# A change to a kernel

A Trainium2 kernel in raw Bass. Each change is traced through the code before it is run; then its result is given, and at the end why.

## The inputs

From the reference program:

~~~python
kernel_name = 'mk_vit_tower_postln_d2_tok_img768_r4_a0de96'
~~~

The reference program's inputs, by name, type and shape:

~~~text
x: float32 [64, 3, 96, 96]
L0_tok_ln_weight: float32 [3840]
L0_tok_ln_bias: float32 [3840]
L0_tok_proj_weight: float32 [192, 3840]
L0_tok_proj_bias: float32 [192]
L0_attn_dw_w: float32 [192, 1, 9]
L0_attn_pw_w: float32 [12, 16, 16]
L0_attn_pw_b: float32 [192]
L0_attn_ak_w: float32 [12, 9, 16]
L0_attn_ak_b: float32 [108]
L0_attn_pt_w: float32 [192, 192]
L0_attn_pt_b: float32 [192]
L0_ffn_gate_w: float32 [8, 192]
L0_ffn_w1: float32 [8, 512, 192]
L0_ffn_w2: float32 [8, 192, 512]
L0_ffn_w3: float32 [8, 512, 192]
L0_ffn_ws1: float32 [512, 192]
L0_ffn_ws2: float32 [192, 512]
L0_ffn_ws3: float32 [512, 192]
L1_attn_w_qkv: float32 [2304, 192]
L1_attn_w_out: float32 [192, 768]
L1_attn_b_out: float32 [192]
L1_attn_scale: float32 [12]
L1_ffn_ln_gamma: float32 [192]
L1_ffn_ln_beta: float32 [192]
L1_ffn_router_w: float32 [192, 8]
L1_ffn_w1: float32 [8, 192, 768]
L1_ffn_w2: float32 [8, 768, 192]
~~~

## The kernel

This version passes the check below. Parts that the changes do not touch are left out, as marked.

~~~python
import numpy as np
from contextlib import ExitStack
import concourse.bass as bass
# ... lines 4 to 9 stand in the diff
AX = mybir.AxisListType.X
P = 128
B, C, IMG, PATCH = 64, 3, 96, 16
GRID = IMG // PATCH
L = GRID * GRID
T = B * L
NT = T // P
D = 192
DB = D - P
WS = 256.0
SHIFTS = 5
PD = PATCH * PATCH * SHIFTS * C
CLASSES = ((5, 294), (5, 294), (4, 168), (3, 12), (1, 192))
KR = sum(n for _, n in CLASSES)
KC, NK = 120, KR // 120
EPS = 1e-5
H, K, IPG = 12, 9, 16
PAD = (K - 1) // 2
NTP = NT + 2 * PAD
HT = NT // 2
HTP = HT + 2 * PAD
HA = P // IPG
E = 8
HID0, HID1 = 512, 768
H1, DH = 12, 64
# ... lines 35 to 43 stand in the diff
ROW = D + 2
AHEAD = 2
class Chain:
    def __init__(self, eng, sem):
        self.eng, self.sem, self.n = eng, sem, 0
    def link(self, ins):
        self.n += 1
        ins.then_inc(self.sem, 1)
        self.eng.wait_ge(self.sem, self.n)
def rows(ap, n):
    return ap.rearrange("(a n) -> a n", a=1).to_broadcast([n, ap.shape[0]])
def five(nc, out, xh, xl, ah, al, b):
    nc.tensor.matmul(out, xh[:, 0], ah, start=True, stop=False)
    nc.tensor.matmul(out, xl[:, 0], ah, start=False, stop=False)
    nc.tensor.matmul(out, xh[:, 0], al, start=False, stop=False)
    nc.tensor.matmul(out, xh[:, 1], b, start=False, stop=False)
    return nc.tensor.matmul(out, xl[0:DB, 1], b[0:DB], start=False, stop=True)
def five_t(nc, out, ah, al, b, xh, xl):
    nc.tensor.matmul(out, ah, xh[:, 0], start=True, stop=False)
    nc.tensor.matmul(out, ah, xl[:, 0], start=False, stop=False)
    nc.tensor.matmul(out, al, xh[:, 0], start=False, stop=False)
    nc.tensor.matmul(out, b, xh[:, 1], start=False, stop=False)
    return nc.tensor.matmul(out, b[0:DB], xl[0:DB, 1], start=False, stop=True)
# ... lines 67 to 80 left out
def pipelined(eng, n, r, *stages):
    lead = max(a for a, _ in stages)
    def peeled(i):
        for a, f in stages:
            if 0 <= i + a < n:
                f(i + a, (i + a) % r, (i + a) // r)
    for i in range(-lead, 0):
        peeled(i)
    with eng.Fori(0, (n - lead) // r) as q:
        for u in range(r):
            for a, f in stages:
                f(r * q + u + a, (u + a) % r, q + (u + a) // r)
    for i in range((n - lead) // r * r, n):
        peeled(i)
def scope(nc, ctx, tag):
    sb = lambda n, s, d=F32: ctx.enter_context(nc.sbuf_tensor(tag + n, s, d))
    ps = lambda n, s, d=F32: ctx.enter_context(nc.psum_tensor(tag + n, s, d))
    def sem(n):
        SPENT.append(nc.alloc_semaphore(tag + n))
        return SPENT[-1]
    return sb, ps, sem
def patch_projection(nc, dr, h, ident):
    ctx = ExitStack()
    with ctx:
        sb, pst, sem = scope(nc, ctx, "pp_")
        x = [sb(f"x{u}", [P, KR]) for u in range(2)]
        xh, xl = sb("xh", [KC, 2, NK, P], F16), sb("xl", [KC, 2, NK, P], F16)
# ... lines 108 to 115 left out
        colsum, bias = sb("colsum", [P, D]), sb("bias", [P, D])
# ... lines 117 to 123 left out
        w_in, small_in = sem("w_in"), sem("small_in")
        x_in = [sem(f"x_in{u}") for u in range(2)]
        link = sem("link")
        ones_set, wsum_done, sums_done, centred, w_hi, w_ready = (
            sem(n) for n in ("ones_set", "wsum_done", "sums_done", "centred", "w_hi", "w_ready"))
        x_transposed, x_counted, hi_done, lo_done, xs_free, mm_done, acc_free = (
            sem(n) for n in ("x_transposed", "x_counted", "hi_done", "lo_done", "xs_free", "mm_done", "acc_free"))
        var_done, std_done = sem("var_done"), sem("std_done")
        block = ctx.enter_context(nc.Block())
        @block.sync
        def _(sp):
            sp.dma_start(wl[:], dr["tok_w"]).then_inc(w_in, 16)
            for u in range(2):
                sp.dma_start(x[u][:], dr["x"][u]).then_inc(x_in[u], 16)
            def load(t, u, i):
                sp.wait_ge(x_transposed, t + 1)
                sp.wait_ge(x_counted, t + 1)
                sp.dma_start(x[u][:], dr["x"][t + 2]).then_inc(x_in[u], 16)
# ... lines 142 to 146 left out
        def _(act):
            act.sem_inc(acc_free, AHEAD)
            for dst, name in ((lnw, "tok_lnw"), (lnb, "tok_lnb"), (negmult, "tok_negmult")):
                act.dma_start(dst[:], dr[name]).then_inc(small_in, 16)
            act.dma_start(pbias[:], dr["tok_b"].rearrange("(a n) -> a n", a=1)).then_inc(small_in, 16)
            act.dma_start(cw[:], rows(dr["tok_class"], P)).then_inc(small_in, 16)
            act.wait_ge(centred, 1)
            nc.scalar.activation(wh[:], wsum[:], ACT.Copy, scale=WS).then_inc(w_hi, 1)
            def split_hi(t, u, i):
                act.wait_ge(x_transposed, t + 1)
                act.wait_ge(mm_done, t + 1)
                nc.scalar.activation(xh[:, u], xt[u][:].rearrange("p (k q) -> p k q", k=NK), ACT.Copy).then_inc(hi_done, 1)
            def evacuate(t, u, i):
                act.wait_ge(mm_done, t + 1 + AHEAD)
                nc.scalar.activation(h[:, t, 0:D], acc[u][:, 0:D], ACT.Copy, scale=1.0 / WS).then_inc(acc_free, 1)
            skewed(act, NT, split_hi, evacuate)
            act.wait_ge(var_done, 1)
            nc.scalar.activation(rstd[:], rstd[:], ACT.Sqrt).then_inc(std_done, 1)
        @block.vector
        def _(dve):
            ch = Chain(dve, link)
            dve.sem_inc(lo_done, AHEAD)
            dve.wait_ge(w_in, 16)
            dve.wait_ge(small_in, 80)
# ... lines 171 to 186 left out
            ins.then_inc(centred, 1)
            dve.wait_ge(w_hi, 1)
            nc.vector.scalar_tensor_tensor(wlo[:], wsum[:], WS, wh[:], ALU.mult, ALU.subtract).then_inc(w_ready, 1)
            def count(t, u, i):
                dve.wait_ge(x_in[u], 16 * (i + 1))
                at = 0
# ... lines 193 to 198 left out
                nc.vector.tensor_tensor(xl[:, u], xt[u][:].rearrange("p (k q) -> p k q", k=NK), xh[:, u],
                                        ALU.subtract).then_inc(lo_done, 1)
            pairs(dve, NT, count)
            dve.wait_ge(lo_done, NT + AHEAD)
# ... lines 203 to 206 left out
            nc.vector.tensor_scalar(rstd[:], mv[:, :, 1], EPS, None, ALU.add).then_inc(var_done, 1)
            dve.wait_ge(std_done, 1)
            dve.wait_ge(acc_free, NT + AHEAD)
# ... lines 210 to 213 left out
        def _(pe):
            pe.sem_inc(mm_done, AHEAD)
# ... lines 216 to 222 left out
            def transpose(t, u, i):
                pe.wait_ge(x_in[u], 16 * (i + 1))
                pe.wait_ge(lo_done, t + 1)
                for k in range(NK):
                    ins = nc.tensor.transpose(xt[u][:, k * P:(k + 1) * P], x[u][:, k * KC:(k + 1) * KC], ident[:])
                ins.then_inc(x_transposed, 1)
            def project(t, u, i):
                pe.wait_ge(lo_done, t + 1 + AHEAD)
# ... lines 231 to 237 left out
def normalise(nc, z, h, xh, xl, ident16, tag, affine=None):
    ctx = ExitStack()
    with ctx:
        sb, pst, sem = scope(nc, ctx, tag)
# ... lines 242 to 245 left out
        link, var_done, std_done, h_done, hi_done, lo_done, t_done, t_used, gb_in = (
            sem(n) for n in ("link", "var_done", "std_done", "h_done", "hi_done", "lo_done", "t_done", "t_used", "gb_in"))
# ... lines 248 to 296 left out
            def transpose(t, u, i):
                pe.wait_ge(t_used, t + 1)
                for n, s in enumerate((sh, sh, sl, sl)):
                    ins = nc.tensor.transpose(ts[u][:, n, :], s[:, t, (n % 2) * P:(n % 2 + 1) * P], ident16[:])
                ins.then_inc(t_done, 1)
            pairs(pe, NT, transpose)
def dynamic_convolution(nc, dr, h, xh, xl):
    ctx = ExitStack()
    with ctx:
        sb, pst, sem = scope(nc, ctx, "dc_")
# ... lines 307 to 314 left out
        mx, rs = sb("mx", [P, NT * H]), sb("rs", [P, NT * H])
# ... lines 316 to 319 left out
        pv = [pst(f"pv{u}", [P, 512]) for u in range(2)]
        w_in, bias_in, w_hi, w_ready, link, plink = (sem(n) for n in ("w_in", "bias_in", "w_hi", "w_ready", "link", "plink"))
        x_ready, edges, conv_done, pw_done, ca_done, c_hi, c_lo = (
            sem(n) for n in ("x_ready", "edges", "conv_done", "pw_done", "ca_done", "c_hi", "c_lo"))
        k_done, k_out, v_done, v_out, centred, exp_done, halo, prod_done, prod_used = (
# ... lines 325 to 382 left out
        def _(dve):
# ... lines 384 to 389 left out
            def values(t, u, i):
                dve.wait_ge(v_done, t + 1)
                nc.vector.scalar_tensor_tensor(v[:, PAD + t, :], pv[u][:, 0:D], 1.0 / WS, ptb[:], ALU.mult, ALU.add).then_inc(v_out, 1)
# ... lines 393 to 425 left out
        def _(pe):
            pe.wait_ge(w_ready, 1)
            def values(t, u, i):
                pe.wait_ge(v_out, t + 1)
                five(nc, pv[u][:, 0:D], xh[:, :, t, :], xl[:, :, t, :], wh[:, O_PT:O_PT + D], wl[:, O_PT:O_PT + D],
                     wh[:, O_PT + D:]).then_inc(v_done, 1)
# ... lines 432 to 451 left out
def experts(nc, dr, x, h, xh, xl, idents, slots, sums, tag, hid, gated, shared):
    ident, tri, ones16 = idents
# ... lines 454 to 462 left out
    with ctx:
        sb, pst, sem = scope(nc, ctx, tag)
# ... lines 465 to 484 left out
        ph = [[pst(f"ph{u}{k}", [P, 512]) for k in range(2)] for u in range(2)]
        px = pst("px", [P, 512])
        pt = pst("pt", [P, nm * P])
        py = pst("py", [P, 512])
        w_in = [sem(f"w_in{u}") for u in range(2)]
        (w_split, w_hi, r_in, r_hi, r_ready, l_done, l_out, link, centred, exp_done, both_done, rank_done, consts_in) = (
            sem(n) for n in ("w_split", "w_hi", "r_in", "r_hi", "r_ready", "l_done", "l_out", "link", "centred", "exp_done",
                             "both_done", "rank_done", "consts_in"))
        fill_set, filled, rows_copied, rows_marked, routed, scattered, sums_in, y_seen = (
            sem(n) for n in ("fill_set", "filled", "rows_copied", "rows_marked", "routed", "scattered", "sums_in", "y_seen"))
        h_done, g_done, t_done, y_done = (sem(n) for n in ("h_done", "g_done", "t_done", "y_done"))
# ... lines 496 to 500 left out
        def _(sp):
# ... lines 502 to 513 left out
            def load(n, u, q):
                at = bass.ds(n * P, P)
# ... lines 516 to 549 left out
        def _(act):
# ... lines 551 to 567 left out
            def rows_hi(n, u, q):
                act.wait_ge(xt_done, n + 1)
                act.wait_ge(h_done, NS + n + 1)
                nc.scalar.activation(xsh[:, u % 2], px[:, 0:2 * P].rearrange("p (c q) -> p c q", c=2), ACT.Copy).then_inc(xh_done, 1)
            def silu_of(base):
                def silu(n, u, q):
                    v = u % 2
                    act.wait_ge(h_done, base + n + 1 + AHEAD)
                    if gated:
                        act.wait_ge(g_done, base + n + 1)
                        nc.scalar.activation(act_out[v][:], ph[v][0][:, 0:hid], ACT.Silu, scale=1.0 / WS).then_inc(silu_done, 1)
                    else:
                        act.wait_ge(t_done, base + n + 1)
                        nc.scalar.activation(g[v][:, 0:wcol], ph[v][0][:, 0:wcol], ACT.Silu, scale=1.0 / WS)
                        nc.scalar.activation(g[v][:, wcol:], ph[v][1][:, 0:wcol], ACT.Silu, scale=1.0 / WS).then_inc(g_done, 1)
                return silu
            def hidden_hi_of(base):
                def hidden_hi(n, u, q):
                    act.wait_ge(t_done, base + n + 1 + AHEAD)
                    act.wait_ge(y_done, base + n + 1)
                    nc.scalar.activation(gh[:, u % 2], pt[:].rearrange("p (m q) -> p m q", m=nm), ACT.Copy).then_inc(gh_done, 1)
# ... lines 589 to 593 left out
        def _(dve):
            ch = Chain(dve, link)
            dve.sem_inc(g_done, AHEAD)
            dve.sem_inc(l_out, AHEAD)
            for one in (y_out, gl_done, xl_done):
                dve.sem_inc(one, 1)
# ... lines 600 to 604 left out
            def logits(t, u, i):
                dve.wait_ge(l_done, t + 1)
                nc.vector.tensor_scalar(lg[:, t, :], ph[u][0][:, 0:E], 1.0 / WS, None, ALU.mult).then_inc(l_out, 1)
            def split_weights(v, i):
                e_ = E * shared if type(i) is int and v + 2 * i == 0 else v + 2 * i - shared
                dve.wait_ge(w_hi, v + 2 * i + 1)
# ... lines 611 to 613 left out
                nc.vector.scalar_tensor_tensor(w[:, e_, O_2L:COLS], st[:, 2 * nw:], WS, w[:, e_, O_2H:O_2L], ALU.mult, ALU.subtract).then_inc(w_split, 1)
# ... lines 615 to 618 left out
            dve.wait_ge(l_out, NT + AHEAD)
            over = lambda a, n: a.rearrange("p (n a) -> p n a", a=1).to_broadcast([a.shape[0], a.shape[1], n])
# ... lines 621 to 623 left out
            TT(lg[:], lg[:], over(m[:], E), ALU.subtract).then_inc(centred, 1)
            dve.wait_ge(exp_done, 1)
# ... lines 626 to 638 left out
            TT(both[:].rearrange("p e t -> p t e"), sel1[:], sel2[:], ALU.add).then_inc(both_done, 1)
# ... lines 640 to 672 left out
            def rows_lo(n, u, q):
                dve.wait_ge(xh_done, n + 1)
                dve.wait_ge(h_done, NS + n + 1)
                TT(xsl[:, u % 2], px[:, 0:2 * P].rearrange("p (c q) -> p c q", c=2), xsh[:, u % 2], ALU.subtract).then_inc(xl_done, 1)
            def gate_of(base):
                def gate(n, u, q):
                    v = u % 2
                    if gated:
                        dve.wait_ge(silu_done, base + n + 1)
                        dve.wait_ge(t_done, base + n + 1)
                        nc.vector.scalar_tensor_tensor(g[v][:], ph[v][1][:, 0:hid], 1.0 / WS, act_out[v][:], ALU.mult, ALU.mult).then_inc(g_done, 1)
                return gate
            def hidden_lo_of(base):
                def hidden_lo(n, u, q):
                    dve.wait_ge(gh_done, base + n + 1)
                    TT(gl[:, u % 2], pt[:].rearrange("p (m q) -> p m q", m=nm), gh[:, u % 2], ALU.subtract).then_inc(gl_done, 1)
                return hidden_lo
            def add_shared(n, u, q):
                dve.wait_ge(y_done, n + 1 + AHEAD)
                nc.vector.scalar_tensor_tensor(h[:, n, :], py[:, 0:D], 1.0 / WS, h[:, n, :], ALU.mult, ALU.add).then_inc(y_out, 1)
            def share(n, u, q):
                dve.wait_ge(y_done, NS + n + 1 + AHEAD)
# ... lines 695 to 702 left out
        def _(pe):
            for two in (h_done, t_done, y_done):
                pe.sem_inc(two, AHEAD)
            pe.wait_ge(r_ready, 1)
            def logits(t, u, i):
                pe.wait_ge(l_out, t + 1)
                five(nc, ph[u][0][:, 0:E], xh[:, :, t, :], xl[:, :, t, :], rh[:, 0, :], rl[:, 0, :], rh[:, 1, :]).then_inc(l_done, 1)
# ... lines 710 to 713 left out
            nc.tensor.matmul(ph[0][1][:, 0:E * NT], ones16[:], cols, start=True, stop=True).then_inc(rank_done, 1)
# ... lines 715 to 741 left out
            def turn_of(base):
                def turn(n, u, q):
                    v = u % 2
                    pe.wait_ge(g_done, base + n + 1 + AHEAD)
                    pe.wait_ge(gl_done, base + n + 1)
                    for k in range(nm):
                        ins = nc.tensor.transpose(pt[:, k * P:(k + 1) * P], g[v][:, k * P:(k + 1) * P], ident[:])
                    ins.then_inc(t_done, 1)
                return turn
            def rows_in(n, u, q):
                pe.wait_ge(x_in[u], 32 * (q + 1))
                pe.wait_ge(xl_done, n + 1)
                nc.tensor.transpose(px[:, 0:P], xb[u][:, 0:P], ident[:])
                nc.tensor.transpose(px[:, P:2 * P], xb[u][:, P:2 * P], ident[:]).then_inc(xt_done, 1)
            if shared:
                pe.wait_ge(w_split, 1)
                own = lambda n: E
                pipelined(pe, NS, 4, (2, first_of(0, lambda n, v: (xh[:, :, n, :], xl[:, :, n, :]), own)), (1, turn_of(0)), (0, second_of(0, own)))
            pe.wait_ge(w_split, ne)
            by_block = lambda n: pe.value_load(eb[0:1, bass.ds(n, 1)], min_val=0, max_val=E - 1)
            pipelined(pe, NB, R, (3, rows_in), (2, first_of(NS, sorted_rows, by_block)), (1, turn_of(NS)), (0, second_of(NS, by_block)))
def attention_weights(nc, dr, h, w, small):
    wqh, wql, wqb, woh, wol = w
    mask, isc, fold = small
    ctx = ExitStack()
# ... lines 767 to 779 stand in the diff
            sp.dma_start(wost[:], dr["at_wout"]).then_inc(w_in, 16)
        @block.scalar
        def _(act):
            act.wait_ge(w_in, 32)
            nc.scalar.activation(wqh[:], wst[:, 0], ACT.Copy, scale=WS)
            nc.scalar.activation(wqb[:], wst[:, 1], ACT.Copy, scale=WS)
            nc.scalar.activation(woh[:], wost[:], ACT.Copy, scale=WS).then_inc(w_hi, 1)
# ... lines 787 to 793 stand in the diff
            nc.vector.scalar_tensor_tensor(wol[:], wost[:], WS, woh[:], ALU.mult, ALU.subtract)
        @block.gpsimd
        def _(pool):
            pool.wait_ge(small_in, 64)
            nc.gpsimd.tensor_tensor(h[:], h[:], bout[:].rearrange("p (a n) -> p a n", a=1).to_broadcast([P, NT, D]), ALU.add)
def attention(nc, dr, h, xh, xl, ident):
# ... lines 800 to 1046 stand in the diff
        def _(pool):
            nc.gpsimd.memset(ident[:], 0.0).then_inc(const_set, 1)
            nc.gpsimd.memset(ident16[:], 0.0).then_inc(const_set, 1)
            nc.gpsimd.memset(ones16[:], 1.0).then_inc(const_set, 1)
            pool.wait_ge(const_set, 3)
            for m in (ident, ident16):
                nc.gpsimd.affine_select(out=m[:], in_=m[:], compare_op=ALU.not_equal, fill=1.0, base=0,
                                        pattern=[[-1, P]], channel_multiplier=1)
            nc.gpsimd.affine_select(out=tri[:], in_=ones16[:], compare_op=ALU.is_gt, fill=0.0, base=0,
                                    pattern=[[1, P]], channel_multiplier=-1)
def recycle_semaphores(nc):
    nc.clear_and_free_semaphores(SPENT)
    SPENT.clear()
    nc.all_engine_barrier()
def build(nc, dr, out, stage):
    SPENT.clear()
    with (nc.sbuf_tensor("h", [P, NT, D], F32) as h, nc.sbuf_tensor("ident", [P, P], F32) as ident,
          nc.sbuf_tensor("ident16", [P, P], F16) as ident16, ExitStack() as stack):
        tri = stack.enter_context(nc.sbuf_tensor("tri", [P, P], F16))
        ones16 = stack.enter_context(nc.sbuf_tensor("ones16", [P, P], F16))
        constants(nc, ident, ident16, tri, ones16)
        slots = nc.dram_tensor("slots", [NB * P, ROW], F32, kind="Internal").ap()
        sums = nc.dram_tensor("sums", [2 * T + RING * P, D], F32, kind="Internal").ap()
        xh = stack.enter_context(nc.sbuf_tensor("xh", [P, 2, NT, P], F16))
        xl = stack.enter_context(nc.sbuf_tensor("xl", [P, 2, NT, P], F16))
# ... lines 1072 to 1109 left out
def lay_out(inp):
# ... lines 1111 to 1132 left out
    pw, ak, pt = f["L0_attn_pw_w"], f["L0_attn_ak_w"], f["L0_attn_pt_w"].T
    w = np.zeros((P, 2 * P + 2 * HA * K + 2 * D), np.float32)
    heads_b = list(range(HA, H)) * 2
    for n in range(HA):
        r = slice(n * IPG, (n + 1) * IPG)
        for g, head in ((0, n), (1, heads_b[n])):
            w[r, g * P + n * IPG:g * P + (n + 1) * IPG] = pw[head].T
            w[r, 2 * P + (g * HA + n) * K:2 * P + (g * HA + n + 1) * K] = ak[head].T
    w[:, 2 * P + 2 * HA * K:2 * P + 2 * HA * K + D] = pt[:P]
    w[:, 2 * P + 2 * HA * K + D:] = np.concatenate([pt[P:], pt[P:]])
    d["dc_w"] = w
    wq = f["L1_attn_w_qkv"].T
    d["at_wqkv"] = np.stack([wq[:P], twice(wq)], 1)
    d["at_wout"] = f["L1_attn_w_out"].T.reshape(NM, P, D).transpose(1, 0, 2).reshape(P, NM * D)
    d["at_bout"] = f["L1_attn_b_out"]
# ... lines 1148 to 1154 stand in the diff
        return np.stack([r[:P], twice(r)], 1)
    def pack(first, second):
        return np.concatenate([first[:P], twice(first), second.reshape(-1, P, D).transpose(1, 0, 2).reshape(P, -1)], 1)
    d["f0_router"] = router(f["L0_ffn_gate_w"].T)
    d["f0_w"] = np.stack([pack(np.concatenate([a.T, c.T], 1), b.T) for a, b, c in
                          [(f["L0_ffn_w1"][e], f["L0_ffn_w2"][e], f["L0_ffn_w3"][e]) for e in range(E)]
                          + [(f["L0_ffn_ws1"], f["L0_ffn_ws2"], f["L0_ffn_ws3"])]])
    d["f1_router"] = router(f["L1_ffn_router_w"])
    d["f1_w"] = np.stack([pack(f["L1_ffn_w1"][e], f["L1_ffn_w2"][e]) for e in range(E)])
    return {k: np.ascontiguousarray(v) for k, v in d.items()}
STAGE = 9
def kernel(**inputs):
    import concourse.bacc as bacc
    from concourse.bass_utils import run_bass_kernel_spmd as run
    d = lay_out(inputs)
    nc = bacc.Bacc("TRN2", target_bir_lowering=False, num_devices=1)
    dr = {k: nc.dram_tensor("in_" + k, v.shape, mybir.dt.from_np(v.dtype), kind="ExternalInput").ap() for k, v in d.items()}
# ... lines 1172 to 1175 left out
~~~

## The check

Each version is built for the chip and then run in the instruction-level simulator with its race detector on. The run must end, and the outputs must be finite and agree with the reference within bounds. A version can fail by a data race, a semaphore race, a deadlock, NaN or inf, wrong values, a read of memory that it has not written, or a refusal by the build. The simulator fills memory that was never written with NaN and refuses most reads of bytes that still belong to an earlier tile.

## Change 1, to the kernel above

~~~diff
--- before.py
+++ after.py
@@ -4,6 +4,7 @@
 from concourse import mybir
 F32 = mybir.dt.float32
 F16 = mybir.dt.float16
+BF16 = mybir.dt.bfloat16
 I32 = mybir.dt.int32
 ALU = mybir.AluOpType
 ACT = mybir.ActivationFunctionType
@@ -35,9 +36,8 @@
 INNER = H1 * DH
 NM = INNER // P
 PAIR = 2 * L
-PG = 32
-NPG = P // PG
-GP = PG // 4
+PAIRS = B // 2
+GP = 4
 NEG = -1e30
 NB = 2 * T // P + E - 1
 RING = 6
@@ -767,13 +767,13 @@
     with ctx:
         sb, pst, sem = scope(nc, ctx, "aw_")
         wst, wost = sb("wst", [P, 2, 3 * INNER]), sb("wost", [P, NM * D])
-        bout = sb("bout", [P, D])
-        w_in, small_in, w_hi, link = (sem(n) for n in ("w_in", "small_in", "w_hi", "link"))
+        bout, mst = sb("bout", [P, D]), sb("mst", [2, (1 + H1 // 2) * PAIR])
+        w_in, small_in, w_hi, isc_inv = (sem(n) for n in ("w_in", "small_in", "w_hi", "isc_inv"))
         block = ctx.enter_context(nc.Block())
         @block.sync
         def _(sp):
             sp.dma_start(bout[:], rows(dr["at_bout"], P)).then_inc(small_in, 16)
-            sp.dma_start(mask[:], dr["at_mask"]).then_inc(small_in, 16)
+            sp.dma_start(mst[:], dr["at_mask"]).then_inc(small_in, 16)
             sp.dma_start(isc[:], dr["at_scale"]).then_inc(small_in, 16)
             sp.dma_start(fold[:], dr["at_fold"]).then_inc(small_in, 16)
             sp.dma_start(wst[:], dr["at_wqkv"]).then_inc(w_in, 16)
@@ -787,7 +787,10 @@
         @block.vector
         def _(dve):
             dve.wait_ge(small_in, 64)
-            nc.vector.reciprocal(isc[:], isc[:])
+            nc.vector.tensor_copy(mask[:], mst[:])
+            nc.vector.reciprocal(isc[:], isc[:]).then_inc(isc_inv, 1)
+            dve.wait_ge(isc_inv, 1)
+            nc.vector.tensor_scalar(isc[:], isc[:], 1.0 / WS, None, ALU.mult)
             dve.wait_ge(w_hi, 1)
             nc.vector.scalar_tensor_tensor(wql[:], wst[:, 0], WS, wqh[:], ALU.mult, ALU.subtract)
             nc.vector.scalar_tensor_tensor(wqb[DB:P], wst[DB:P, 1], WS, wqb[DB:P], ALU.mult, ALU.subtract)
@@ -800,247 +803,234 @@
     ctx = ExitStack()
     with ctx:
         sb, pst, sem = scope(nc, ctx, "at_")
-        GT = PG * NT
-        HG = GT // 2
+        GT = GP * PAIR
         NH = H1 // 2
         W6 = NH * PAIR
+        HALF = INNER // 2
         wqh, wql, wqb = (sb(n, [P, 3 * INNER], F16) for n in ("wqh", "wql", "wqb"))
         woh, wol = sb("woh", [P, NM * D], F16), sb("wol", [P, NM * D], F16)
-        mask, isc, fold = sb("mask", [PAIR, PAIR]), sb("isc", [P, NM]), sb("fold", [P, P])
+        mask, isc, fold = sb("mask", [2, PAIR + W6], BF16), sb("isc", [P, NM]), sb("fold", [P, P])
         attention_weights(nc, dr, h, (wqh, wql, wqb, woh, wol), (mask, isc, fold))
         oh, ol = sb("oh", [P, NM, NT, P], F16), sb("ol", [P, NM, NT, P], F16)
-        xgh, xgl = sb("xgh", [P, 2, GT], F16), sb("xgl", [P, 2, GT], F16)
-        qk = sb("qk", [P, 2 * NM, GT])
-        qkh, qkl = sb("qkh", [P, 2 * NM, GT], F16), sb("qkl", [P, 2 * NM, GT], F16)
+        xgh, xgl = sb("xgh", [P, 2, T], F16), sb("xgl", [P, 2, T], F16)
+        qk = [sb(f"qk{u}", [P, 2 * NM, GT]) for u in range(2)]
+        ss = [sb(f"ss{u}", [P, 2, GT]) for u in range(2)]
+        sq = [sb(f"sq{u}", [P, GT]) for u in range(2)]
         eps = sb("eps", [P, 1])
-        sq = [sb(f"sq{u}", [P, HG]) for u in range(2)]
-        ss = sb("ss", [P, 2, 2, HG])
+        qs = [sb(f"qs{u}", [P, 2 * NM, PAIR]) for u in range(2)]
+        qsh, qsl = sb("qsh", [P, 2, 2 * NM, PAIR], F16), sb("qsl", [P, 2, 2 * NM, PAIR], F16)
         vh, vl = sb("vh", [PAIR, 2, INNER], F16), sb("vl", [PAIR, 2, INNER], F16)
         sm = [sb(f"sm{u}", [PAIR, 2, W6]) for u in range(2)]
         mx, rs = [[sb(f"{n}{u}", [PAIR, H1]) for u in range(2)] for n in ("mx", "rs")]
-        ph, pl = sb("ph", [PAIR, 2, W6], F16), sb("pl", [PAIR, 2, W6], F16)
-        pss = [pst(f"pss{u}", [P, 512]) for u in range(2)]
-        pv = [pst(f"pv{u}", [P, 512]) for u in range(2)]
-        pt = [pst(f"pt{u}", [P, 512]) for u in range(2)]
-        po = [pst(f"po{u}", [P, 512]) for u in range(2)]
-        (p_done, p_out, sq_done, sq_used, ss_done, fold_done, root_done, rn_done, scaled, qk_hi, qk_lo) = (sem(n) for n in (
-            "p_done", "p_out", "sq_done", "sq_used", "ss_done", "fold_done", "root_done", "rn_done", "scaled", "qk_hi", "qk_lo"))
-        (v_done, v_hi, v_lo, s_done, s_out, mx_done, centred, exp_done, rs_done, prob_done, t_done, t_hi, t_lo, o_done, o_hi, o_lo, rs_inv, rn_ready) = (
-            sem(n) for n in ("v_done", "v_hi", "v_lo", "s_done", "s_out", "mx_done", "centred", "exp_done", "rs_done", "prob_done",
-                             "t_done", "t_hi", "t_lo", "o_done", "o_hi", "o_lo", "rs_inv", "rn_ready"))
-        eps_set, grouped = sem("eps_set"), sem("grouped")
-        NP = 4 * NM
+        ph, pl = sb("ph", [PAIR, 2, 2, W6], F16), sb("pl", [PAIR, 2, 2, W6], F16)
+        pq = pst("pq", [P, 512])
+        pss = pst("pss", [P, 2, 512])
+        pv = pst("pv", [P, 2, 512])
+        pt = pst("pt", [P, 2, 512])
+        po = pst("po", [P, 512])
+        pq_done, pq_out, sq_done, sq_used, root_done, rn_done, rn_ready = (sem(n) for n in (
+            "pq_done", "pq_out", "sq_done", "sq_used", "root_done", "rn_done", "rn_ready"))
+        USES = 2 * NM + 2
+        qk_lo, s_done, t_done, o_done = (sem(n) for n in ("qk_lo", "s_done", "t_done", "o_done"))
+        centred, v_lo, t_lo, o_lo = (sem(n) for n in ("centred", "v_lo", "t_lo", "o_lo"))
+        scaled, qk_hi, mx_done, exp_done, rs_done, rs_inv, prob_done, v_done, v_hi, t_hi, o_hi = (sem(n) for n in (
+            "scaled", "qk_hi", "mx_done", "exp_done", "rs_done", "rs_inv", "prob_done", "v_done", "v_hi", "t_hi", "o_hi"))
+        eps_set, grouped, p_done, p_out = (sem(n) for n in ("eps_set", "grouped", "p_done", "p_out"))
         block = ctx.enter_context(nc.Block())
-        tiles = lambda x, c, lo, n, p, np_: x[:, c, lo:lo + n, bass.ds(p, np_)]
         head = lambda hd: ((hd % 2) * DH, hd // 2)
+        heads = lambda a: a.rearrange("p a (m n) -> p (a m) n", n=PAIR)
+        over = lambda a: a[:].rearrange("p (n a) -> p n a", a=1).to_broadcast([PAIR, H1, PAIR])
+        def use_of(u, place):
+            k = 5 * (u % GP) + place
+            return {12: 12, 14: 13}.get(k) if k >= 2 * NM else k
         @block.tensor
         def _(pe):
-            with pe.Fori(0, NPG) as g:
-                for n in range(NP):
-                    m, hf = n // 2, n % 2
-                    pe.wait_ge(p_out, g * NP + n + 1)
-                    c = slice(m * P, (m + 1) * P)
-                    if n == 0:
-                        pe.wait_ge(grouped, g + 1)
-                    xs = [x[:, :, hf * HG:(hf + 1) * HG] for x in (xgh, xgl)]
-                    five_t(nc, pv[n % 2][:, 0:HG], wqh[:, c], wql[:, c], wqb[:, c], *xs).then_inc(p_done, 1)
-                for n in range(4):
-                    pe.wait_ge(ss_done, g * 4 + n + 1)
-                    pe.wait_ge(root_done, g * 4 + n + 1)
-                    nc.tensor.matmul(pt[n % 2][:, 0:HG], fold[:], ss[:, n // 2, n % 2, :], start=True, stop=True).then_inc(fold_done, 1)
-                pe.wait_ge(qk_lo, g * 2 * NM + 2 * NM + 1)
-                def scores(j):
-                    pe.wait_ge(v_lo, g * GP + j + 1)
-                    for half in range(2):
-                        ins = None
-                        xs = [x[:, :, j * PAIR:(j + 1) * PAIR] for x in (xgh, xgl)]
-                        c = slice(2 * INNER + half * (INNER // 2), 2 * INNER + (half + 1) * (INNER // 2))
-                        ins = five(nc, pv[half][0:PAIR, 0:INNER // 2], *xs, wqh[:, c], wql[:, c], wqb[:, c])
-                    ins.then_inc(v_done, 1)
-                    pe.wait_ge(s_out, g * GP + j + 1)
-                    for hd in range(H1):
-                        o, m = head(hd)
-                        out = pss[hd % 2][0:PAIR, m * PAIR:(m + 1) * PAIR]
-                        part = lambda t, mm: t[o:o + DH, mm, j * PAIR:(j + 1) * PAIR]
-                        for k, (a, b) in enumerate(((qkh, qkh), (qkl, qkh), (qkh, qkl))):
-                            ins = nc.tensor.matmul(out, part(a, m), part(b, NM + m), start=(k == 0), stop=(k == 2))
-                    ins.then_inc(s_done, 1)
-                def mix(j):
-                    pe.wait_ge(prob_done, g * GP + j + 1)
-                    pe.wait_ge(t_lo, g * GP + j + 1)
-                    for hd in range(H1):
-                        ins = nc.tensor.transpose(pt[hd % 2][0:PAIR, hd // 2 * PAIR:(hd // 2 + 1) * PAIR],
-                                                  sm[j % 2][:, hd % 2, hd // 2 * PAIR:(hd // 2 + 1) * PAIR], ident[0:PAIR, 0:PAIR])
-                    ins.then_inc(t_done, 1)
-                    pe.wait_ge(t_lo, g * GP + j + 2)
-                    pe.wait_ge(o_lo, g * GP + j + 1)
-                    for hd in range(H1):
-                        o, m = head(hd)
-                        out = po[0][o:o + DH, m * PAIR:(m + 1) * PAIR]
-                        for k, (a, b) in enumerate(((vh, ph), (vl, ph), (vh, pl))):
-                            ins = nc.tensor.matmul(out, a[:, j % 2, hd * DH:(hd + 1) * DH], b[:, hd % 2, m * PAIR:(m + 1) * PAIR],
-                                                   start=(k == 0), stop=(k == 2))
-                    ins.then_inc(o_done, 1)
-                scores(0)
-                for j in range(GP):
-                    if j + 1 < GP:
-                        scores(j + 1)
-                    mix(j)
-            pe.wait_ge(o_hi, NPG * GP)
-            pe.wait_ge(o_lo, NPG * GP + 1)
+            pe.wait_ge(grouped, 1)
+            def ahead(place):
+                def step(n, u, q):
+                    k, g, v = use_of(u, place), 2 * q + u // GP, u // GP
+                    if k is None:
+                        return
+                    pe.wait_ge(pq_out, g * USES + k + 1)
+                    if k < 2 * NM:
+                        c = slice(k * P, (k + 1) * P)
+                        xs = [x[:, :, bass.ds(g * GT, GT)] for x in (xgh, xgl)]
+                        five_t(nc, pq[:, 0:GT], wqh[:, c], wql[:, c], wqb[:, c], *xs).then_inc(pq_done, 1)
+                    else:
+                        i = k - 2 * NM
+                        pe.wait_ge(sq_used, g * 2 * NM + (i + 1) * NM + AHEAD)
+                        nc.tensor.matmul(pq[:, 0:GT], fold[:], ss[v][:, i, :], start=True, stop=True).then_inc(pq_done, 1)
+                return (7, step)
+            def scores(n, u, q):
+                v = u % 2
+                pe.wait_ge(qk_lo, n + 1 + AHEAD)
+                pe.wait_ge(centred, n + 1)
+                for par in range(2):
+                    nc.tensor.matmul(pss[0:PAIR, par, 0:W6], mask[:, 0:PAIR], mask[:, PAIR:], start=True, stop=False)
+                for hd in range(H1):
+                    o, m = head(hd)
+                    for k, (a, b) in enumerate(((qsh, qsh), (qsl, qsh), (qsh, qsl))):
+                        ins = nc.tensor.matmul(pss[0:PAIR, hd % 2, m * PAIR:(m + 1) * PAIR], a[o:o + DH, v, m, :], b[o:o + DH, v, NM + m, :],
+                                               start=False, stop=(k == 2))
+                ins.then_inc(s_done, 1)
+            def values(n, u, q):
+                pe.wait_ge(v_lo, n + 1)
+                xs = [x[:, :, bass.ds(n * PAIR, PAIR)] for x in (xgh, xgl)]
+                for half in range(2):
+                    c = slice(2 * INNER + half * HALF, 2 * INNER + (half + 1) * HALF)
+                    ins = five(nc, pv[0:PAIR, half, 0:HALF], *xs, wqh[:, c], wql[:, c], wqb[:, c])
+                ins.then_inc(v_done, 1)
+            def turn(n, u, q):
+                pe.wait_ge(prob_done, n + 1)
+                pe.wait_ge(t_lo, n + 1)
+                for hd in range(H1):
+                    c = slice(hd // 2 * PAIR, (hd // 2 + 1) * PAIR)
+                    ins = nc.tensor.transpose(pt[0:PAIR, hd % 2, c], sm[u % 2][:, hd % 2, c], ident[0:PAIR, 0:PAIR])
+                ins.then_inc(t_done, 1)
+            def mix(n, u, q):
+                v = u % 2
+                pe.wait_ge(t_lo, n + 2)
+                pe.wait_ge(v_lo, n + 2)
+                pe.wait_ge(o_lo, n + 1)
+                for hd in range(H1):
+                    o, m = head(hd)
+                    for k, (a, b) in enumerate(((vh, ph), (vl, ph), (vh, pl))):
+                        ins = nc.tensor.matmul(po[o:o + DH, m * PAIR:(m + 1) * PAIR], a[:, v, hd * DH:(hd + 1) * DH],
+                                               b[:, v, hd % 2, m * PAIR:(m + 1) * PAIR], start=(k == 0), stop=(k == 2))
+                ins.then_inc(o_done, 1)
+            pipelined(pe, PAIRS, 2 * GP, ahead(0), (2, scores), ahead(1), (1, values), ahead(2), (1, turn), ahead(3), (0, mix), ahead(4))
+            pe.wait_ge(o_hi, PAIRS)
+            pe.wait_ge(o_lo, PAIRS + 1)
             def project(t, u, i):
-                pe.wait_ge(p_out, NPG * NP + t + 1)
+                pe.wait_ge(p_out, t + 1)
                 for k, (a, b) in enumerate(((oh, woh), (ol, woh), (oh, wol))):
                     for m in range(NM):
-                        ins = nc.tensor.matmul(pv[u][:, 0:D], a[:, m, t, :], b[:, m * D:(m + 1) * D], start=(k == m == 0), stop=(k == 2 and m == NM - 1))
+                        ins = nc.tensor.matmul(pv[:, u, 0:D], a[:, m, t, :], b[:, m * D:(m + 1) * D], start=(k == m == 0), stop=(k == 2 and m == NM - 1))
                 ins.then_inc(p_done, 1)
             pairs(pe, NT, project)
         @block.scalar
         def _(act):
-            act.sem_inc(p_out, AHEAD)
-            act.sem_inc(root_done, AHEAD)
-            with act.Fori(0, NPG) as g:
-                for n in range(NP):
-                    m, hf = n // 2, n % 2
-                    act.wait_ge(p_done, g * NP + n + 1)
-                    act.wait_ge(sq_used, g * NP + n + 1)
-                    if n == 0:
-                        act.wait_ge(qk_lo, g * 2 * NM + 1)
-                        act.wait_ge(scaled, g * 2 * NM + 1)
-                    to = ss[:, m // NM, hf, :] if m % NM == 0 else sq[n % 2][:]
-                    nc.scalar.activation(to, pv[n % 2][:, 0:HG], ACT.Square, scale=1.0 / WS).then_inc(sq_done, 1)
-                    nc.scalar.activation(qk[:, m, hf * HG:(hf + 1) * HG], pv[n % 2][:, 0:HG], ACT.Copy, scale=1.0 / WS).then_inc(p_out, 1)
-                for n in range(4):
-                    act.wait_ge(fold_done, g * 4 + n + 1)
-                    nc.scalar.activation(ss[:, n // 2, n % 2, :], pt[n % 2][:, 0:HG], ACT.Sqrt).then_inc(root_done, 1)
-                act.wait_ge(root_done, g * 4 + 4 + AHEAD)
-                act.wait_ge(eps_set, 1)
-                nc.scalar.activation(ss[:], ss[:], ACT.Sqrt, bias=eps[:]).then_inc(rn_done, 1)
-                for m in range(2 * NM):
-                    act.wait_ge(scaled, g * 2 * NM + m + 2)
-                    if m == 0:
-                        act.wait_ge(s_done, g * GP + 1)
-                    nc.scalar.activation(qkh[:, m, :], qk[:, m, :], ACT.Copy).then_inc(qk_hi, 1)
-                def values(j):
-                    n = g * GP + j
-                    act.wait_ge(v_done, n + 2)
-                    act.wait_ge(o_done, n + 1)
-                    for half in range(2):
-                        ins = nc.scalar.activation(vh[:, j % 2, half * (INNER // 2):(half + 1) * (INNER // 2)], pv[half][0:PAIR, 0:INNER // 2], ACT.Copy, scale=1.0 / WS)
-                    ins.then_inc(v_hi, 1)
-                def probabilities(j):
-                    n = g * GP + j
-                    act.wait_ge(centred, n + 1)
-                    nc.scalar.activation(sm[j % 2][:], sm[j % 2][:], ACT.Exp).then_inc(exp_done, 1)
-                def transposed(j):
-                    n = g * GP + j
-                    act.wait_ge(t_done, n + 1 + AHEAD)
-                    act.wait_ge(o_done, n + AHEAD)
-                    for par in range(2):
-                        ins = nc.scalar.activation(ph[:, par, :], pt[par][0:PAIR, 0:W6], ACT.Copy)
-                    ins.then_inc(t_hi, 1)
-                    act.wait_ge(o_done, n + 1 + AHEAD)
-                    nc.scalar.activation(oh[:, :, :, bass.ds(g * PG + 4 * j, 4)], po[0][:, 0:W6].rearrange("p (m t q) -> p m t q", m=NM, q=4), ACT.Copy).then_inc(o_hi, 1)
-                values(0)
-                probabilities(0)
-                for j in range(GP):
-                    if j + 1 < GP:
-                        values(j + 1)
-                        probabilities(j + 1)
-                    transposed(j)
+            act.sem_inc(pq_out, 1)
+            def ahead(place):
+                def step(n, u, q):
+                    k, g, v = use_of(u, place), 2 * q + u // GP, u // GP
+                    if k is None:
+                        return
+                    act.wait_ge(pq_done, g * USES + k + 1)
+                    if k < 2 * NM:
+                        act.wait_ge(sq_used, g * 2 * NM + k + 1)
+                        to = ss[v][:, k // NM, :] if k % NM == 0 else sq[k % 2][:]
+                        nc.scalar.activation(to, pq[:, 0:GT], ACT.Square, scale=1.0 / WS).then_inc(sq_done, 1)
+                        nc.scalar.activation(qk[v][:, k, :], pq[:, 0:GT], ACT.Copy, scale=isc[:, k:k + 1] if k < NM else 1.0 / WS).then_inc(pq_out, 1)
+                    else:
+                        nc.scalar.activation(ss[v][:, k - 2 * NM, :], pq[:, 0:GT], ACT.Copy).then_inc(pq_out, 1)
+                return (7, step)
+            def roots(n, u, q):
+                if u % GP == GP - 1:
+                    g, v = 2 * q + u // GP, u // GP
+                    act.wait_ge(pq_out, (g + 1) * USES + 1)
+                    nc.scalar.activation(ss[v][:], ss[v][:], ACT.Sqrt).then_inc(root_done, 1)
+                    act.wait_ge(root_done, g + 1)
+                    nc.scalar.activation(ss[v][:], ss[v][:], ACT.Sqrt, bias=eps[:]).then_inc(rn_done, 1)
+            def scaled_hi(n, u, q):
+                act.wait_ge(scaled, n + 1)
+                act.wait_ge(s_done, n + 1)
+                nc.scalar.activation(qsh[:, u % 2], qs[u % 2][:], ACT.Copy).then_inc(qk_hi, 1)
+            def values_hi(n, u, q):
+                act.wait_ge(v_done, n + 1)
+                act.wait_ge(o_done, n + 1)
+                nc.scalar.activation(vh[:, u % 2].rearrange("p (a n) -> p a n", a=2), pv[0:PAIR, :, 0:HALF], ACT.Copy, scale=1.0 / WS).then_inc(v_hi, 1)
+            def exponentials(n, u, q):
+                act.wait_ge(centred, n + 2)
+                nc.scalar.activation(sm[u % 2][:], sm[u % 2][:], ACT.Exp).then_inc(exp_done, 1)
+            def turned_hi(n, u, q):
+                act.wait_ge(t_done, n + 1 + AHEAD)
+                act.wait_ge(o_done, n + 1)
+                nc.scalar.activation(ph[:, u % 2], pt[0:PAIR, :, 0:W6], ACT.Copy).then_inc(t_hi, 1)
+            def mixed_hi(n, u, q):
+                act.wait_ge(o_done, n + 1 + AHEAD)
+                nc.scalar.activation(oh[:, :, :, bass.ds(n * 4, 4)], po[:, 0:W6].rearrange("p (m t q) -> p m t q", m=NM, q=4), ACT.Copy).then_inc(o_hi, 1)
+            act.wait_ge(eps_set, 1)
+            pipelined(act, PAIRS, 2 * GP, ahead(0), (3, scaled_hi), ahead(1), (1, values_hi), (2, exponentials), ahead(2),
+                      (1, turned_hi), (7, roots), ahead(3), (0, mixed_hi), ahead(4))
         @block.vector
         def _(dve):
+            dve.sem_inc(p_out, AHEAD)
+            for one in (centred, v_lo, t_lo, o_lo):
+                dve.sem_inc(one, 1)
             nc.vector.memset(eps[:], 1e-8).then_inc(eps_set, 1)
-            with dve.Fori(0, NPG) as g:
-                dve.wait_ge(v_done, g * GP + 1)
-                for a, b in ((xgh, xh), (xgl, xl)):
-                    for c in range(2):
-                        ins = nc.vector.tensor_copy(a[:, c, :].rearrange("f (j t q) -> f j t q", t=NT, q=4),
-                                                    b[:, c, :, bass.ds(g * PG, PG)].rearrange("f t (j q) -> f j t q", q=4))
-                ins.then_inc(grouped, 1)
-                dve.wait_ge(rn_done, g + 1)
-                nc.vector.reciprocal(ss[:], ss[:]).then_inc(rn_ready, 1)
-                dve.wait_ge(rn_ready, g + 1)
-                for m in range(2 * NM):
-                    w = qk[:, m, :].rearrange("p (a n) -> p a n", a=2)
-                    if m < NM:
-                        ins = nc.vector.scalar_tensor_tensor(w, w, isc[:, m:m + 1], ss[:, 0], ALU.mult, ALU.mult)
-                    else:
-                        ins = nc.vector.tensor_tensor(w, w, ss[:, 1], ALU.mult)
-                    ins.then_inc(scaled, 1)
-                def scores(j):
-                    n = g * GP + j
-                    s = sm[j % 2]
-                    dve.wait_ge(v_hi, n + 1)
-                    for half in range(2):
-                        c = slice(half * (INNER // 2), (half + 1) * (INNER // 2))
-                        ins = nc.vector.scalar_tensor_tensor(vl[:, j % 2, c], pv[half][0:PAIR, 0:INNER // 2], 1.0 / WS, vh[:, j % 2, c], ALU.mult, ALU.subtract)
-                    ins.then_inc(v_lo, 1)
-                    dve.wait_ge(s_done, n + 2)
-                    dve.wait_ge(t_done, n + 1)
-                    mk = mask[:].rearrange("p (a n) -> p a n", a=1).to_broadcast([PAIR, NH, PAIR])
-                    for par in range(2):
-                        ins = nc.vector.tensor_tensor(s[:, par, :].rearrange("p (m n) -> p m n", m=NH), pss[par][0:PAIR, 0:W6].rearrange("p (m n) -> p m n", m=NH), mk, ALU.add)
-                    ins.then_inc(s_out, 1)
-                    dve.wait_ge(s_out, n + 2)
-                    nc.vector.tensor_reduce(mx[j % 2][:], s[:].rearrange("p a (m n) -> p (a m) n", n=PAIR), AX, ALU.max).then_inc(mx_done, 1)
-                    dve.wait_ge(mx_done, n + 1)
-                    s3 = s[:].rearrange("p a (m n) -> p (a m) n", n=PAIR)
-                    nc.vector.tensor_tensor(s3, s3, mx[j % 2][:].rearrange("p (n a) -> p n a", a=1).to_broadcast([PAIR, H1, PAIR]), ALU.subtract).then_inc(centred, 1)
-                def sums(j):
-                    n = g * GP + j
-                    dve.wait_ge(exp_done, n + 1)
-                    nc.vector.tensor_reduce(rs[j % 2][:], sm[j % 2][:].rearrange("p a (m n) -> p (a m) n", n=PAIR), AX, ALU.add).then_inc(rs_done, 1)
-                    dve.wait_ge(rs_done, n + 1)
-                    nc.vector.reciprocal(rs[j % 2][:], rs[j % 2][:]).then_inc(rs_inv, 1)
-                def transposed(j):
-                    n = g * GP + j
-                    dve.wait_ge(t_hi, n + 1)
-                    for par in range(2):
-                        ins = nc.vector.tensor_tensor(pl[:, par, :], pt[par][0:PAIR, 0:W6], ph[:, par, :], ALU.subtract)
-                    ins.then_inc(t_lo, 1)
-                    dve.wait_ge(o_hi, n + 1)
-                    at = bass.ds(g * PG + 4 * j, 4)
-                    nc.vector.tensor_tensor(ol[:, :, :, at], po[0][:, 0:W6].rearrange("p (m t q) -> p m t q", m=NM, q=4), oh[:, :, :, at], ALU.subtract).then_inc(o_lo, 1)
-                scores(0)
-                sums(0)
-                for j in range(GP):
-                    if j + 1 < GP:
-                        scores(j + 1)
-                        sums(j + 1)
-                    transposed(j)
+            for a, b in ((xgh, xh), (xgl, xl)):
+                for c in range(2):
+                    ins = nc.vector.tensor_copy(a[:, c, :].rearrange("f (s t q) -> f s t q", t=NT, q=4),
+                                                b[:, c].rearrange("f t (s q) -> f s t q", q=4))
+            ins.then_inc(grouped, 1)
+            def roots(n, u, q):
+                if u % GP == GP - 1:
+                    g, v = 2 * q + u // GP, u // GP
+                    dve.wait_ge(rn_done, g + 1)
+                    nc.vector.reciprocal(ss[v][:], ss[v][:]).then_inc(rn_ready, 1)
+            def scale(n, u, q):
+                g, v, j = 2 * q + u // GP, u // GP, u % GP
+                c = slice(j * PAIR, (j + 1) * PAIR)
+                if j == 0:
+                    dve.wait_ge(rn_ready, g + 1)
+                dve.wait_ge(qk_lo, n + 1)
+                for i in range(2):
+                    m = slice(i * NM, (i + 1) * NM)
+                    ins = nc.vector.tensor_tensor(qs[u % 2][:, m, :], qk[v][:, m, c], ss[v][:, i:i + 1, c].to_broadcast([P, NM, PAIR]), ALU.mult)
+                ins.then_inc(scaled, 1)
+            def centre(n, u, q):
+                v = u % 2
+                s = pss[0:PAIR, :, 0:W6].rearrange("p a (m n) -> p a m n", n=PAIR)
+                dve.wait_ge(s_done, n + 1 + AHEAD)
+                nc.vector.tensor_reduce(mx[v][:].rearrange("p (a m) -> p a m", a=2), s, AX, ALU.max).then_inc(mx_done, 1)
+                dve.wait_ge(mx_done, n + 1)
+                dve.wait_ge(t_done, n + 1)
+                nc.vector.tensor_tensor(sm[v][:].rearrange("p a (m n) -> p a m n", n=PAIR), s,
+                                        mx[v][:].rearrange("p (a m n) -> p a m n", a=2, n=1).to_broadcast([PAIR, 2, NH, PAIR]), ALU.subtract).then_inc(centred, 1)
+            def values_lo(n, u, q):
+                dve.wait_ge(v_hi, n + 1)
+                two = lambda a: a.rearrange("p (a n) -> p a n", a=2)
+                nc.vector.scalar_tensor_tensor(two(vl[:, u % 2]), pv[0:PAIR, :, 0:HALF], 1.0 / WS, two(vh[:, u % 2]), ALU.mult, ALU.subtract).then_inc(v_lo, 1)
+            def sums(n, u, q):
+                v = u % 2
+                dve.wait_ge(exp_done, n + 1)
+                nc.vector.tensor_reduce(rs[v][:], heads(sm[v][:]), AX, ALU.add).then_inc(rs_done, 1)
+                dve.wait_ge(rs_done, n + 1)
+                nc.vector.reciprocal(rs[v][:], rs[v][:]).then_inc(rs_inv, 1)
+            def turned_lo(n, u, q):
+                dve.wait_ge(t_hi, n + 1)
+                nc.vector.tensor_tensor(pl[:, u % 2], pt[0:PAIR, :, 0:W6], ph[:, u % 2], ALU.subtract).then_inc(t_lo, 1)
+            def mixed_lo(n, u, q):
+                dve.wait_ge(o_hi, n + 1)
+                at = bass.ds(n * 4, 4)
+                nc.vector.tensor_tensor(ol[:, :, :, at], po[:, 0:W6].rearrange("p (m t q) -> p m t q", m=NM, q=4), oh[:, :, :, at], ALU.subtract).then_inc(o_lo, 1)
+            pipelined(dve, PAIRS, 2 * GP, (3, scale), (2, centre), (1, values_lo), (2, sums), (1, turned_lo), (0, mixed_lo), (7, roots))
             def project(t, u, i):
-                dve.wait_ge(p_done, NPG * NP + t + 1)
-                nc.vector.scalar_tensor_tensor(h[:, t, :], pv[u][:, 0:D], 1.0 / WS, h[:, t, :], ALU.mult, ALU.add).then_inc(p_out, 1)
+                dve.wait_ge(p_done, t + 1)
+                nc.vector.scalar_tensor_tensor(h[:, t, :], pv[:, u, 0:D], 1.0 / WS, h[:, t, :], ALU.mult, ALU.add).then_inc(p_out, 1)
             pairs(dve, NT, project)
         @block.gpsimd
         def _(pool):
-            pool.sem_inc(sq_used, AHEAD)
-            pool.sem_inc(t_done, AHEAD)
-            pool.sem_inc(o_done, AHEAD)
-            for one in (v_lo, s_out, t_lo, o_lo, qk_lo, scaled, s_done, v_done):
-                pool.sem_inc(one, 1)
-            with pool.Fori(0, NPG) as g:
-                for n in range(NP):
-                    m, hf = n // 2, n % 2
-                    to = ss[:, m // NM, hf, :]
-                    pool.wait_ge(sq_done, g * NP + n + 1)
-                    if m % NM == 0:
+            for two in (sq_used, qk_lo, s_done, t_done, o_done):
+                pool.sem_inc(two, AHEAD)
+            def ahead(n, u, q):
+                g, v = 2 * q + u // GP, u // GP
+                for k in range(5 * (u % GP), min(5 * (u % GP) + 5, 2 * NM)):
+                    pool.wait_ge(sq_done, g * 2 * NM + k + 1)
+                    if k % NM == 0:
+                        pool.wait_ge(sq_used, g * 2 * NM + k + AHEAD)
                         pool.sem_inc(sq_used, 1)
-                        continue
-                    nc.gpsimd.tensor_tensor(to, to, sq[n % 2][:], ALU.add).then_inc(sq_used, 1)
-                    if m % NM == NM - 1:
-                        pool.wait_ge(sq_used, g * NP + n + 1 + AHEAD)
-                        pool.sem_inc(ss_done, 1)
-                for m in range(2 * NM):
-                    pool.wait_ge(qk_hi, g * 2 * NM + m + 1)
-                    nc.gpsimd.tensor_tensor(qkl[:, m, :], qk[:, m, :], qkh[:, m, :], ALU.subtract).then_inc(qk_lo, 1)
-                def scale(j):
-                    pool.wait_ge(rs_inv, g * GP + j + 1)
-                    s3 = sm[j % 2][:].rearrange("p a (m n) -> p (a m) n", n=PAIR)
-                    nc.gpsimd.tensor_tensor(s3, s3, rs[j % 2][:].rearrange("p (n a) -> p n a", a=1).to_broadcast([PAIR, H1, PAIR]), ALU.mult).then_inc(prob_done, 1)
-                for j in range(GP):
-                    scale(j)
+                    else:
+                        to = ss[v][:, k // NM, :]
+                        nc.gpsimd.tensor_tensor(to, to, sq[k % 2][:], ALU.add).then_inc(sq_used, 1)
+            def scaled_lo(n, u, q):
+                pool.wait_ge(qk_hi, n + 1)
+                nc.gpsimd.tensor_tensor(qsl[:, u % 2], qs[u % 2][:], qsh[:, u % 2], ALU.subtract).then_inc(qk_lo, 1)
+            def probabilities(n, u, q):
+                pool.wait_ge(rs_inv, n + 1)
+                nc.gpsimd.tensor_tensor(heads(sm[u % 2][:]), heads(sm[u % 2][:]), over(rs[u % 2]), ALU.mult).then_inc(prob_done, 1)
+            pipelined(pool, PAIRS, 2 * GP, (3, scaled_lo), (2, probabilities), (7, ahead))
 def constants(nc, ident, ident16, tri, ones16):
     with nc.semaphore("const_set") as const_set, nc.Block() as block:
         @block.gpsimd
@@ -1148,7 +1138,8 @@
     d["at_scale"] = np.repeat(f["L1_attn_scale"].reshape(NM, 2).T, DH, 0)
     d["at_fold"] = np.tile(np.eye(DH, dtype=np.float32), (2, 2))
     image = np.arange(PAIR) % 4 // 2
-    d["at_mask"] = np.where(image[:, None] == image, 0, NEG).astype(np.float32)
+    own = (image == np.arange(2)[:, None]).astype(np.float32)
+    d["at_mask"] = np.concatenate([own, np.tile((1 - own) * NEG, (1, H1 // 2))], 1).astype(np.float32)
     d["f1_gamma"], d["f1_beta"] = f["L1_ffn_ln_gamma"], f["L1_ffn_ln_beta"]
     d["consts"] = np.concatenate([np.arange(E, 0, -1), P * np.arange(NT), np.arange(NB)]).astype(np.float32)
     def router(r):
~~~

### Trace

1. Hunks in order.
 - `BF16` is added. `PG`/`NPG` go, `PAIRS = 32` and `GP = 4` arrive.
 - `attention_weights`: `mst` [2, 504] is staged, copied to bf16 `mask`, and `isc` is inverted then scaled.
 - `attention` SBUF: `GT` is 288, `xgh/xgl` hold all T, and `qk`, `ss`, `sq`, `qs` come in pairs. PSUM is now `pq`, `pss`, `pv`, `pt`, `po`.
 - PE, Act, DVE and Pool bodies now use `pipelined(…, PAIRS, 2 * GP, …)`, with new waits on `sq_used`, `qk_lo`, `s_done`, `t_done`, `o_done`, `centred`, `v_lo`, `t_lo`, `o_lo`.
 - `lay_out`: `at_mask` becomes a rank-2 factor.

2. Mask shapes. NH = 6, so `mst` is 7·72 = 504 columns and `mask` is 72+432 = 504. `own` is [2, 72], and the tiled part is [2, 432]. The product is NEG where the images differ and 0 otherwise, and bf16 holds -1e30. `tensor_copy(mask[:], mst[:])` waits `small_in` 64, which is four DMAs of 16. `isc` is read again only after `dve.wait_ge(isc_inv, 1)`. With scale 1/(s·WS) on q's evacuation, the later `1.0 / WS` for k is consistent.

3. Space. PSUM takes 1+2+2+2+1 = 8 banks. A 288-column fp32 row is 1152 bytes, and 432 columns are 1728, so each fits a bank. SBUF in the attention scope is roughly 161 KB: `oh/ol` 55, `qk` 28, `xg` 18, weights 18, the rest about 42. The outer tensors add about 34 KB. The sum near 195 KB stays below 208 KiB by more than 5 KiB.

4. Pipeline indices. lead = 7, r = 8, (32-7)//8 = 3 trips, and the peeled tail runs i = 24..31. Stage lead 7 at i = -7 gives n = 0, and the last n = 31 comes at i = 24. g = 2q + u//4 = n//4, eight groups. `use_of` gives k = 0..11, then 12 at (u%4 = 2, place 2) and 13 at (2, place 4), so USES = 14 is exact. `pq_out` starts at 1, and `roots` waits (g+1)·14+1, the full count.

5. Could the engines block each other? In iteration i, PE `scores(i+2)` needs `qk_lo` i+5, which is 2 plus pairs up to i+2, done by Pool in iteration i-1. Act `ahead(2)` needs Pool use 5j finished, and Pool reaches it after `probabilities(i+2)`. That needs `sums(i+2)`, which needs Act's `exponentials(i+2)`, placed before Act's `ahead(2)`. DVE's `values_lo(i+1)` comes before `sums`, and Act's `values_hi` precedes it. PE k = 13 needs uses up to 11, and Pool does 10 and 11 in that iteration after Act's `ahead(1)`. No cycle appears. The first and last trips only drop stages.

6. Reuse of the double buffers.
 - `ss[v]`/`qk[v]`: group g's first Square falls in iteration 4g-7. Act's `scaled_hi(4g-5)` in iteration 4g-8 waited for `scaled` 4g-4, so the last `scale` of group g-2 is over.
 - `qs`: `scale(n)` waits `qk_lo` n+1, meaning pairs up to n-2.
 - `sm[v]`: `centre` waits `t_done` n+1, meaning turns up to n-2.
 - `rs[v]`: `sums(n)` follows `exp(n)`, then `centred(n)`, then turn n-2, which waited on `prob_done`.
 - `vh`, `ph`: `o_done` n+1 covers mix n-2. `po`, `pt`, `pv`, `pss` each wait on their lo/centred count.
 These hold.

7. The sums of squares on Pool need the same care. Pool does `nc.gpsimd.tensor_tensor(to, to, sq[k % 2][:], ALU.add).then_inc(sq_used, 1)` with `to = ss[v][:, k // NM, :]`. Before it stands only `pool.wait_ge(sq_done, g * 2 * NM + k + 1)`. What orders add k after add k-1, which wrote the same `to`?
 Take g = 0. `sq_used` starts at 2. k = 0 waits 2 and increments to 3. k = 1 reads `ss` from Act's Square 0, covered by `sq_done` 2, and writes `ss`. k = 2 waits `sq_done` ≥ 3. Act issued Square 2 after `sq_used` ≥ 3, satisfied already by k = 0. PE's use 2 waited `pq_out` ≥ 3, which only Act's evacuations raise. So no wait in the chain to Square 2 includes completion of add 1, and add 2 reads and writes the bytes add 1 may still be writing.
 In general Act's `sq_used` ≥ 12g+k+1 covers uses up to k-2, never k-1.

8. In the removed code the halves alternated: `to = ss[:, m // NM, hf, :]`, so the previous writer of `to` was two uses back, and the AHEAD = 2 wait covered it exactly. Dropping the alternating halves, so that each `k` is one 288-column use, shortened that distance to one. The waits kept the distance of two. The only self-wait on Pool, `pool.wait_ge(sq_used, g * 2 * NM + k + AHEAD)`, is in the k % NM == 0 branch, which does not add.

9. Does Pool's own order save it? Each Q7 core works its own 16 partitions, so on silicon the same core may keep this order. The Trainium skill's GPSIMD engine reference says consecutive Pool instructions are no barrier between cores, and names cross-core reads as the stale case. The two adds have identical partitions, so that particular hazard is absent. Nevertheless no semaphore orders the pair. The printed code waits on its own engine in comparable places: `pool.wait_ge(const_set, 3)` between Pool memsets and in-place selects, `act.wait_ge(root_done, g + 1)`, `dve.wait_ge(rs_done, n + 1)`. A detector that goes by completion would report adds 1 and 2. Whether it exempts Pool is not shown.

10. A second place is the PE mask product. It contracts partitions 0..1 and writes both `pss` banks. The hd = 1 products contract partitions 64..127 into bank 1. The skill's PSUM page warns of different row tiles writing one bank. Between them stand only the hd = 0 products, and no wait. Matmuls complete in program order by the tensor engine page. This is another bank access without a wait, of concern only if the two are in one tiling mode.

11. Tail: `p_out` starts at 2 on DVE, and `project` in PE waits t+1 after `o_hi` 32 and `o_lo` 33. `pv` was released by `v_lo`. `grouped` guards `xgh/xgl`, and all `eps` readers follow `eps_set`. These close.

12. Weighing: arithmetic, counts and space hold and no deadlock is seen. The flaw met first is the in-place accumulation on Pool at k = 2 of group 0, which nothing printed orders. The forecast is a data race, with a pass remaining possible if Pool's queue order counts as completion order.

Verdict before the run: it fails with a data race (chance of passing: 42 in 100).

### Result

The version failed with a data race.

~~~text
RaceCondition: Single-core race (core 0)
READ(at_ss0) without proper synchronization with prior op WRITE(at_ss0) which is Pool instruction #131, but this READ is only synchronized with Pool instructions through #130.
Prior Instruction I-8476 :  PL TensorTensor wait:S[at_sq_done]>=2 out=[dt.float32@at_ss0_set:[[576, 128], [1, 288]]] in=[dt.float32@at_ss0_set:[[576, 128], [1, 288]], dt.float32@at_sq1_set:[[288, 128], [1, 288]]] op=AluOpType.add  update:S[at_sq_used]++1
Current Instruction I-8478 :  PL TensorTensor wait:S[at_sq_done]>=3 out=[dt.float32@at_ss0_set:[[576, 128], [1, 288]]] in=[dt.float32@at_ss0_set:[[576, 128], [1, 288]], dt.float32@at_sq0_set:[[288, 128], [1, 288]]] op=AluOpType.add  update:S[at_sq_used]++1
~~~

## Why change 1 failed

Another version passed the same check. Against the failing version:

~~~diff
--- before.py
+++ after.py
@@ -871,7 +871,7 @@
                     o, m = head(hd)
                     for k, (a, b) in enumerate(((qsh, qsh), (qsl, qsh), (qsh, qsl))):
                         ins = nc.tensor.matmul(pss[0:PAIR, hd % 2, m * PAIR:(m + 1) * PAIR], a[o:o + DH, v, m, :], b[o:o + DH, v, NM + m, :],
-                                               start=False, stop=(k == 2))
+                                               start=False, stop=(k == 2 and hd >= H1 - 2))
                 ins.then_inc(s_done, 1)
             def values(n, u, q):
                 pe.wait_ge(v_lo, n + 1)
@@ -1018,8 +1018,8 @@
                 g, v = 2 * q + u // GP, u // GP
                 for k in range(5 * (u % GP), min(5 * (u % GP) + 5, 2 * NM)):
                     pool.wait_ge(sq_done, g * 2 * NM + k + 1)
+                    pool.wait_ge(sq_used, g * 2 * NM + k + AHEAD)
                     if k % NM == 0:
-                        pool.wait_ge(sq_used, g * 2 * NM + k + AHEAD)
                         pool.sem_inc(sq_used, 1)
                     else:
                         to = ss[v][:, k // NM, :]
~~~

`GT = GP * PAIR` makes each use of Pool with `k % NM` not 0 one 288-column add into `to = ss[v][:, k // NM, :]`, so adds k-1 and k share their bytes inside a group of six. Before add k stands only `pool.wait_ge(sq_done, g * 2 * NM + k + 1)`.

For g = 0, `sq_used` starts at 2 and k = 0 raises it to 3. Act's Square 2 waits only for 3, so `sq_done` can reach 3 while add 1 (I-8476, Pool #131) is unfinished. Add 2 (I-8478) then reads `at_ss0`, synchronised only through #130.

The rule comes from the message: program order on Pool does not order a read after a write without a completion wait or an explicit drain.

The removed kernel had `hf = n % 2` in `to`. The previous writer was two uses back, and Act's `sq_used` wait covered it.

The repair puts `pool.wait_ge(sq_used, g * 2 * NM + k + AHEAD)` before every use. At k = 2 it demands 4, which means uses 0 and 1 are complete, so it is a real cure. The other changed line sets only the `stop` flag of the score products on PE and touches neither `sq_used` nor `ss`.

Harm on a chip is not run. Both adds start at the same partition and span 128, so each core rereads its own share. The GPSIMD page describes stale reads across different cores and does not settle this case.

The trace in hindsight. The forecast was right. Step 7 decided it: it named adds 1 and 2 of group 0, the pair in the message, and step 8 gave the lost distance of two uses.

The result settles step 9's doubt: the checker does not exempt Pool's own queue. Step 10's concern, the mask product and the `hd = 1` products reaching one bank from different row tiles, is still present in the passing version. The simulator raised nothing there, and the chip is not run.

To carry over. When a change drops the alternating halves of an accumulator, recount how many uses back its last writer stands. Then check that a completion wait, on the same engine too, covers that distance.
